# A change to a kernel

A Trainium2 kernel in raw Bass for eight cores. Each change is traced through the code before it is run; then its result is given, and at the end why.

## The inputs

The reference program's inputs, by name, type and shape, before any split over the cores:

~~~text
L0_attn_x: float32 [4, 1024, 128]
L0_attn_ln_w: float32 [128]
L0_attn_ln_b: float32 [128]
L0_attn_W_in: float32 [128, 512]
L0_attn_conv_w: float32 [256, 1, 4]
L0_attn_conv_b: float32 [256]
L0_attn_W_xproj: float32 [256, 136]
L0_attn_W_dt: float32 [8, 256]
L0_attn_b_dt: float32 [256]
L0_attn_A_log: float32 [256, 64]
L0_attn_D: float32 [256]
L0_attn_W_out: float32 [256, 128]
L0_ffn_wqkv: float32 [2, 128, 1536]
L0_ffn_q_scale: float32 [2, 64]
L0_ffn_k_scale: float32 [2, 64]
L0_ffn_wo: float32 [2, 512, 128]
L0_ffn_ln_g: float32 [2, 128]
L0_ffn_ln_b: float32 [2, 128]
L0_ffn_w1: float32 [2, 128, 682]
L0_ffn_b1: float32 [2, 682]
L0_ffn_w2: float32 [2, 341, 128]
L0_ffn_b2: float32 [2, 128]
L0_c: float32 [4, 128]
L0_wmod: float32 [128, 768]
~~~

## The kernel

This version passes the check below. Parts that the changes do not touch are left out, as marked.

~~~python
from contextlib import ExitStack
import numpy as np
import concourse.bass as bass
from concourse import mybir
F32 = mybir.dt.float32
BF16 = mybir.dt.bfloat16
ALU = mybir.AluOpType
ACT = mybir.ActivationFunctionType
AX = mybir.AxisListType.X
P = 128
BATCHES = 4
CORES = 8
# ... lines 13 to 15 left out
NC2 = L // BANK
# ... lines 17 to 22 left out
GRP = 32
NG = 2 * NS // GRP
LAYERS = 2
HEADS = 8
DH = 64
WIN = 64
PAIRS = HEADS // 2
INNER = HEADS * DH
HID = int(D * 4 * 2 / 3)
FB = 3
FROWS = [min(P, HID - P * f) for f in range(FB)]
OWN = 9 * WIN
REACH = LAYERS * (WIN + 2)
HALO = 4
LIVE = OWN + HALO
WARM = L - LIVE
OFF = L - OWN
LW = LIVE // NC2
KEPT = L - OWN
assert OWN - REACH + HALO >= KEPT and LIVE % NC2 == 0
AW = OWN + WIN
CW = AW // NC2
A0 = L - AW
NWIN = OWN // WIN
# ... lines 47 to 52 stand in the diff
TILES = BANK // P
T_BLOCKS = 4
T_PAIRS = T_BLOCKS // 2
# ... lines 56 to 72 left out
LN2 = float(np.log(2.0))
NORM_SHIFT = 20
# ... lines 75 to 82 left out
    def wait(self, k=None):
        self.eng.wait_ge(self.sem, self.k if k is None else k)
FFN_IN_ATTN = {7: [("wo", 0, 0)], 8: [("dev", 0, 0)], 9: [("var", 0, 0)], 11: [("norm", 0, 0)]}
FFN_BETWEEN = [[("ag", 0, 0), ("wo", 1, 0), ("ag", 0, 1), ("ag", 0, 2), ("dev", 1, 0), ("w2", 0, 0), ("var", 1, 0)],
# ... lines 87 to 96 stand in the diff
W2_BANKS = (3, 5)
def row_banks(ch, f, last):
    return (0, 1) if f == 1 and (ch == 0 or last) else (6, 7)
VECS = {"ln_w": 1, "ln_b": 1, "c": 1, "flag": 1, "conv_b": HALVES, "D": HALVES, "qk": 4 * LAYERS,
        "ln_g": LAYERS, "ln_b2": LAYERS, "b2": LAYERS, "b1": 2 * FB * LAYERS}
def adaln_block(nc, x, vecs, W_in, conv_w, W_xproj, W_dt, A_log, W_out, wqkv, wo, w1, w2, wmod,
                k_ident, k_centre, k_heads, k_spread, k_mask, k_tables, out):
    b_rows = nc.dram_tensor("b_rows", (NS, L), F32, kind="Internal").ap()
    c_rows = nc.dram_tensor("c_rows", (NS, UPRIGHT), F32, kind="Internal").ap()
    with ExitStack() as ctx:
        def sb(name, shape, dt=F32):
            return ctx.enter_context(nc.sbuf_tensor(name, shape, dt))
        def sem(name):
            return ctx.enter_context(nc.semaphore(name))
        ps = ctx.enter_context(nc.psum_tensor("ps", [P, 8, BANK], F32))
        def banks(first, n=NC2, rows=slice(0, P)):
            return ps[rows, first:first + n, :].rearrange("p a b -> p (a b)")
        ident = sb("ident", [P, P])
        ident16 = sb("ident16", [P, P], BF16)
        centre = sb("centre", [P, P])
        mean_col = sb("mean_col", [P, 1])
        ln_var = sb("ln_var", [P, NC2, CWIN])
        rstd = sb("rstd", [P, NC2, CWIN])
        minus_half = sb("minus_half", [P, 1])
        xT = sb("xT", [P, L])
        hres = sb("hres", [P, L])
        hf = sb("hf", [P, AW])
        lnA = sb("lnA", [P, L])
        lnB = sb("lnB", [P, L])
        fin = sb("fin", [P, AW])
        mod = sb("mod", [P, 6])
        gate = sb("gate", [P, 2])
        gtmp = sb("gtmp", [P, 2, 2])
        silu_c = sb("silu_c", [P, 1])
        vec_s = sb("vec_s", [P, sum(VECS.values())])
        at, col = {}, 0
        for name, width in VECS.items():
            at[name], col = vec_s[:, col:col + width], col + width
# ... lines 135 to 142 stand in the diff
        used = [0]
        def carve(n):
            a = arena[:, used[0]:used[0] + n]
            used[0] += n
            assert used[0] <= ARENA, used[0]
            return a
        def carve3(a, n):
            return carve(a * n).rearrange("p (a n) -> p a n", a=a)
        zs = carve3(HALVES, LIVE)
        zt = carve3(T_BLOCKS, DI)
        gated_t = carve3(T_BLOCKS, DI)
        up_C = [carve3(HALVES, UPRIGHT) for _ in range(2)]
        turned_C = [carve(2 * DI) for _ in range(TURNS)]
        xn = carve(L + TAPS - 1)
        w_in = carve(2 * DI)
        w_taps = carve3(TAPS, P)
        conv_cols = carve(TAPS)
        A = carve3(HALVES, NS)
        w_x = carve3(HALVES, RANK + 2 * NS)
# ... lines 162 to 193 left out
        first_weights = sb("first_weights", [P, 3 * INNER + 2 * INNER + PAIRS * D + 2 * HID + FB * D + 4 * AW])
# ... lines 195 to 198 left out
        weights = [layer_weights(take_first), layer_weights(carve)]
        w_qkv, w_rot, w_1 = ([w[k] for w in weights] for k in ("qkv", "rot", "1"))
        w_o = [w["o"].rearrange("p (a n) -> p a n", a=PAIRS) for w in weights]
        w_2 = [w["2"].rearrange("p (a n) -> p a n", a=FB) for w in weights]
        tables = [w["tables"].rearrange("p (a n) -> p a n", a=4) for w in weights]
        hs = carve(AW)
        fs = carve(AW)
        gbuf = carve3(FB, CW)
        abuf = carve3(FB, CW)
        qbd = carve(PAIRS * (NWIN + 1) * P).rearrange("p (a w n) -> p a w n", a=PAIRS, w=NWIN + 1)
        kT = carve3(PAIRS, AW)
        vtok = carve3(NWIN, INNER)
# ... lines 211 to 222 stand in the diff
        srec = carve3(2, PAIRS)
        fdev, fsq = lnB[:, 0:CW], lnB[:, BANK:BANK + CW]
        names = """consts_in mod_in mamba_in attn_in silu_c mod_ps mod_sb consts_ok prep_ok a_ok
            x_in ln_dev ln_sq ln_var_ps ln_eps ln_rstd ln_bc ln_kept hres_ok xn_ok xi_ps conv_ok xc_ps z_ps u_ok zs_ok
            dtr_ps dtr_ok bc_ps bc_ok b_out c_out c_in dt_ps sp_abs sp_y series_ok sp_ok du_ok up_free up_acc
# ... lines 228 to 234 stand in the diff
            vec_step act_step pool_step pool_series marks""".split()
        s = {n: sem(n) for n in names}
        b_in = [sem(f"b_in{k}") for k in range(ROWS_B)]
        norm_loads = [(centre[:], k_centre), (xT[:], x)]
        mod_loads = [(vec_s[:], vecs), (wmod_s, wmod), (ident[:], k_ident)]
# ... lines 240 to 261 left out
        def _(sp):
# ... lines 263 to 270 left out
            sp.dma_start(heads[:], k_heads).then_inc(s["consts_in"], 16)
# ... lines 272 to 290 left out
            for l in range(LAYERS):
                sp.wait_ge(s["v_ok"], ATILES * (l + 1) + 2)
                sp.dma_start(vtok[0:WIN, 1:NWIN:2, :], vtok[WIN:P, 0:NWIN - 1:2, :]).then_inc(s["v_moved"], 16)
                sp.dma_start(vtok[WIN:P, 1:NWIN:2, :], vtok[0:WIN, 2:NWIN:2, :]).then_inc(s["v_moved"], 16)
            for ch, (c0, c1) in enumerate(FCOLS):
                sp.wait_ge(s["end_ok"], ch + 1)
                sp.dma_start(out[:, c0 - WIN:c1 - WIN], xT[:, A0 + c0:A0 + c1]).then_inc(s["stored"], 16)
            sp.wait_ge(s["stored"], 16 * NC2)
        @block.tensor
        def _(pe):
# ... lines 301 to 305 left out
            def on_all_rows(bank, ch, width, tiles):
                for t in range(tiles):
                    mm = pe.matmul(ps[:, bank, t * width:(t + 1) * width],
                                   rstd[0:width, ch, t:t + 1].broadcast_to([width, P]), ident[0:width, 0:width],
# ... lines 310 to 321 left out
            def ln_roots(q):
                for ch in range(NC2):
                    pe.wait_ge(s["ln_rstd"], NC2 * q + ch + 1)
# ... lines 325 to 331 stand in the diff
            pe.wait_ge(s["silu_c"], 1)
            for j in range(6):
# ... lines 334 to 340 left out
            for ch in range(NC2):
                pe.wait_ge(s["xn_ok"], ch + 1)
                pe.matmul(ps[:, 2 + ch, :], w_in[:, P:DI], chunk(xn, ch, first=TAPS - 1), start=True, stop=True)\
                    .then_inc(s["xi_ps"], 1)
            for ch in range(NC2):
                for k in range(TAPS):
                    mm = pe.matmul(ps[:, ch, :], w_taps[:, k, :], chunk(xn, ch, first=k),
# ... lines 348 to 384 left out
            for b in range(T_BLOCKS):
                for m in range(HALVES):
                    mm = pe.matmul(ps[:, 5, b * NS:(b + 1) * NS], u[:, m, T0 + b * P:T0 + (b + 1) * P],
                                   w_x[:, m, RANK + NS:], start=(b == 0 and m == 0), stop=(m == HALVES - 1),
                                   skip_group_check=True)
# ... lines 390 to 414 left out
            def sum_pair(G, k):
                pe.wait_ge(s["ht_ok"], T_PAIRS * G + k + 1)
                pe.matmul(ps[:, k, :], ident[:], turned_C[(T_PAIRS * G + k) % TURNS], start=False, stop=False,
                          skip_group_check=True).then_inc(s["yt_acc"], 1)
            def sum_upright(G):
                pe.wait_ge(s["hc_ok"], G + 1)
                pe.wait_ge(s["dbu_ok"], min(G + 5, NS))
                pe.matmul(ps[:, UP_BANK, 0:HALVES * UPRIGHT], ident[:], up_C[G % 2].rearrange("p a n -> p (a n)"),
                          start=False, stop=False, skip_group_check=True).then_inc(s["y_up"], 1)
# ... lines 424 to 434 left out
            for k in range(T_PAIRS):
                pe.wait_ge(s["gated_t"], k + 1)
                for b in range(2):
                    for m in range(HALVES):
                        mm = pe.transpose(ps[:, 7 - 4 * k, m * DI + b * P:m * DI + (b + 1) * P],
                                          gated_t[:, 2 * k + b, m * P:(m + 1) * P], ident[:])
# ... lines 441 to 449 left out
            deviations(lambda ch: chunk(xT, ch, CW, A0), [(s["x1_ok"], ch + 1) for ch in range(NC2)])
            ln_variances(2)
            ln_roots(2)
# ... lines 453 to 459 stand in the diff
                pe.matmul(ps[:, st % 2, 0:c1 - c0], w_qkv[l][:, col:col + P], hs[:, c0:c1], start=True, stop=True)
                pe.matmul(ps[:, 2 + st % 2, 0:c1 - c0], w_rot[l][:, col:col + P], hs[:, c0:c1],
                          start=True, stop=True).then_inc(s["qk_ps"], 1)
            def values(l, t):
                n = ATILES * l + t
                pe.wait_ge(s["v_ok"], n + 1)
# ... lines 466 to 476 stand in the diff
                for w in range(max(ch * CWIN, 1), (ch + 1) * CWIN):
# ... lines 478 to 499 stand in the diff
                          skip_group_check=True)
                for hp in range(PAIRS):
                    mm = pe.matmul(ps[:, n % 2, hp * P:(hp + 1) * P], qbd[:, hp, w + 1, :],
                                   kT[:, hp, w * WIN:(w + 2) * WIN], start=False, stop=True, skip_group_check=True)
                mm.then_inc(s["sim_ps"], 1)
            def turn(l, w):
# ... lines 506 to 508 left out
                for hp in range(PAIRS):
                    mm = pe.transpose(ps[:, 2 + n % 2, hp * P:(hp + 1) * P], pr[:, n % 2, hp * P:(hp + 1) * P], ident[:])
                mm.then_inc(s["pt_ps"], 1)
            def weigh(l, w):
# ... lines 513 to 522 left out
                mm.then_inc(s["o_ps"], 1)
            def ffn(l, what, ch, f):
                K = NC2 * l + ch
                c0, c1 = FCOLS[ch]
                width = c1 - c0
                if what == "wo":
                    pe.wait_ge(s["o_ok"], NWIN * l + c1 // WIN)
# ... lines 530 to 535 left out
                if what == "dev":
# ... lines 537 to 539 left out
                    pe.matmul(ps[:, 5, 0:width], centre[:], fs[:, c0:c1], start=True, stop=True).then_inc(s["f_dev"], 1)
                if what == "var":
                    pe.wait_ge(s["f_sq"], K + 1)
                    pe.wait_ge(s["f_kept"], K + 1)
                    variances(5, fsq, 0, WIN, width // WIN).then_inc(s["f_var"], 1)
                if what == "norm":
                    pe.wait_ge(s["f_rstd"], K + 1)
                    on_all_rows(5, ch, WIN, width // WIN).then_inc(s["f_bc"], 1)
                if what == "ag":
                    rows, o = FROWS[f], f * P
# ... lines 550 to 557 left out
                    pe.matmul(ps[0:rows, a_bank, 0:width], w_1[l][:, o:o + rows], fin[:, c0:c1], start=True, stop=True)
                    pe.matmul(ps[0:rows, g_bank, 0:width], w_1[l][:, HID + o:HID + o + rows], fin[:, c0:c1],
                              start=True, stop=True).then_inc(s["ag_ps"], 1)
                if what == "w2":
                    for k, rows in enumerate(FROWS):
                        pe.wait_ge(s["ff_ok"], FB * K + k + 1)
                        mm = pe.matmul(ps[:, W2_BANKS[ch], 0:width], w_2[l][0:rows, k, :], abuf[0:rows, k, 0:width],
                                       start=(k == 0), stop=(k == FB - 1))
                    mm.then_inc(s["w2_ps"], 1)
            pe.wait_ge(s["attn_in"], 32)
            pe.wait_ge(s["consts_in"], 16)
            pe.wait_ge(s["ident16_ok"], 1)
            for l in range(LAYERS):
                pe.wait_ge(weights_in[l], 16 * N_LOADS)
                pe.wait_ge(weights_ok[l], N_SCALED)
# ... lines 573 to 583 stand in the diff
                    for piece in FFN_IN_PROJ.get(st, ()):
                        if l:
                            ffn(l - 1, *piece)
                scores(l, 0)
                for g in range(NWIN + 3):
# ... lines 589 to 592 left out
                    for piece in FFN_IN_ATTN.get(g, ()):
# ... lines 594 to 598 left out
                    for j in LATE_INV_AT.get(g, ()):
                        inverse(l, PAIRS + j)
# ... lines 601 to 606 left out
        def _(act):
            own = Steps(act, s["act_step"])
            def ln_squares(q):
                width, tiles = LN_TILES[q]
                for ch in range(NC2):
                    act.wait_ge(s["ln_dev"], NC2 * q + ch + 1)
                    act.activation(lnB[:, ch * BANK:ch * BANK + width * tiles], ps[:, 4 + ch, 0:width * tiles],
                                   ACT.Square).then_inc(s["ln_sq"], 1)
            def ln_eps(q):
                width, tiles = LN_TILES[q]
                for ch in range(NC2):
                    act.wait_ge(s["ln_var_ps"], NC2 * q + ch + 1)
                    act.activation(ln_var[0:width, ch, 0:tiles], ps[0:width, 6 + ch, 0:tiles], ACT.Identity,
                                   bias=epsv[0:width, 0:1]).then_inc(s["ln_eps"], 1)
# ... lines 621 to 626 left out
            for m, src, ready in ((1, u[:, 1, :], (s["conv_ok"], 1)), (0, banks(0), (s["xc_ps"], NC2))):
                act.wait_ge(*ready)
                act.activation(u[:, m, :], src, ACT.Silu, bias=at["conv_b"][:, m:m + 1]).then_inc(s["u_ok"], 1)
# ... lines 630 to 634 left out
            def rows_copy(ch):
                act.wait_ge(s["bc_ps"], ch + 1)
                act.copy(bc[:, ch * BANK:(ch + 1) * BANK], ps[:, 4 + ch, :]).then_inc(s["bc_ok"], 1)
            for m in range(HALVES):
# ... lines 639 to 642 left out
                act.activation(spY[:, m, :], spY[:, m, :], ACT.Exp, scale=-1.0).then_inc(s["sp_y"], 1)
            act.wait_ge(s["sp_y"], HALVES)
            table(act, LOG)
            for m in range(HALVES):
                act.activation(spL[:, m, :], spY[:, m, :], ACT.Ln, bias=epsv[:, 1:2]).then_inc(s["sp_ok"], 1)
            act.wait_ge(s["z_ps"], 1)
            act.copy(zt.rearrange("p a n -> p (a n)"), banks(6)).then_inc(s["zs_ok"], 1)
# ... lines 650 to 653 left out
            act.copy(C_cols.rearrange("p a n -> p (a n)"), ps[:, 5, 0:T_BLOCKS * NS]).then_inc(s["ct_ok"], 1)
            def decays(G, m):
                if G:
                    act.wait_ge(s["h_ok"], HALVES * (G - 1) + m + 1)
                act.activation(decay(m), steps[:, m, :], ACT.Exp, scale=A[:, m, G:G + 1]).then_inc(s["da_ok"], 1)
            def turned_outputs(G, k):
# ... lines 660 to 664 left out
                for b in range(2):
                    o = act.activation(turned_C[n % TURNS][:, b * DI:(b + 1) * DI], bank[:, b * DI:(b + 1) * DI], ACT.Copy,
                                       scale=C_cols[:, 2 * k + b, G:G + 1])
# ... lines 668 to 690 left out
            act.copy(zs[:, :, UPRIGHT:UPRIGHT + 2 * P], ps[:, 7, :].rearrange("p (a n) -> p a n", a=HALVES))\
                .then_inc(s["gated"], 1)
            ln_squares(2)
            ln_eps(2)
# ... lines 695 to 728 stand in the diff
                act.wait_ge(s["prob_ok"], n + 1)
                for hp in range(PAIRS):
                    cols = slice(hp * P, (hp + 1) * P)
                    e = act.activation(ex[:, n % 2, cols], ps[:, n % 2, cols], ACT.Exp, bias=nmax[:, n % 2, hp:hp + 1],
                                       scale=qinv[:, w + 1, hp:hp + 1])
                e.then_inc(s["exp_ok"], 1)
            def turned(l, w):
                n = NWIN * l + w
                act.wait_ge(s["pt_ps"], n + 3)
                act.wait_ge(s["o_ps"], n + 1)
                act.copy(pT[:, n % 2, :], ps[:, 2 + n % 2, :]).then_inc(s["pt_ok"], 1)
            def ffn(l, what, ch, f):
                K = NC2 * l + ch
                width = FCOLS[ch][1] - FCOLS[ch][0]
                if what == "dev":
                    act.wait_ge(s["f_dev"], K + 1)
                    act.activation(fsq[:, 0:width], ps[:, 5, 0:width], ACT.Square).then_inc(s["f_sq"], 1)
                if what == "var":
                    act.wait_ge(s["f_var"], K + 1)
                    tiles = width // WIN
                    act.activation(ln_var[0:WIN, ch, 0:tiles], ps[0:WIN, 5, 0:tiles], ACT.Identity,
                                   bias=epsv[0:WIN, 0:1]).then_inc(s["f_eps"], 1)
                if what == "ag":
                    rows = FROWS[f]
# ... lines 753 to 755 left out
                    act.activation(gbuf[0:rows, f, 0:width], ps[0:rows, row_banks(ch, f, l == LAYERS - 1)[1], 0:width],
                                   ACT.Gelu, bias=b1s[0:rows, l, 1, f:f + 1]).then_inc(s["g_ok"], 1)
            def prepare_weights(l, part):
                if part == 0:
                    act.wait_ge(weights_in[l], 16 * N_LOADS)
                if part < 2:
                    act.copy(head_halves(w_rot[l])[:, :, part, :], head_halves(w_qkv[l])[:, :, 1 - part, :])\
                        .then_inc(weights_ok[l], 1)
                else:
                    t = part - 2
                    act.activation(tables[l][:, t, :], tables[l][:, t, :], ACT.Copy, scale=qv[:, l, t:t + 1])\
                        .then_inc(weights_ok[l], 1)
            for name in ("v_ok", "sq_ok", "exp_ok", "pt_ok"):
# ... lines 769 to 782 stand in the diff
                        if l:
# ... lines 784 to 796 stand in the diff
                        table(act, GELU)
                    for piece in FFN_IN_ATTN.get(g, ()):
# ... lines 799 to 805 left out
        def _(dve):
            own = Steps(dve, s["vec_step"])
            def ln_cols(q, ch):
                width, tiles = LN_TILES[q]
                return slice(ch * BANK, ch * BANK + width * tiles)
# ... lines 811 to 815 left out
            def ln_end(q, dst, scale, shift, inc, off=0, chunks=range(NC2)):
                width, tiles = LN_TILES[q]
                n = width * tiles
                for ch in chunks:
                    cols = ln_cols(q, ch)
# ... lines 821 to 829 left out
                    else:
                        dve.tensor_scalar(part, lnA[:, cols], scale, shift, ALU.mult, ALU.add).then_inc(s[inc], 1)
# ... lines 832 to 866 left out
            dve.tensor_copy(ident16[:], ident[:]).then_inc(s["ident16_ok"], 1)
# ... lines 868 to 883 left out
            dve.tensor_copy(dtr[0:RANK], banks(2, rows=slice(0, RANK))).then_inc(s["dtr_ok"], 1)
# ... lines 885 to 974 left out
            for ch in range(NC2):
                cols = slice(WARM + ch * LW, WARM + (ch + 1) * LW)
                dve.wait_ge(s["mix_ps"], ch + 1)
                dve.scalar_tensor_tensor(xT[:, cols], ps[:, 4 + ch, 0:LW], gate[:, 0:1], xT[:, cols],
                                         ALU.mult, ALU.add).then_inc(s["x1_ok"], 1)
            ln_keep(2)
            dve.sem_inc(s["halves_ok"], 2)
            for name in ("k_ok", "f_out", "o_ok"):
                dve.sem_inc(s[name], 1)
            dve.memset(hs[DH:P, 0:1], 0.0)
            def shift(ch):
                c0, c1 = ch * CW, (ch + 1) * CW
# ... lines 987 to 1010 stand in the diff
                if k == 1:
                    own.wait()
                    own.done(dve.tensor_tensor(t, t, y, ALU.mult))
                if k == 2:
                    own.wait()
                    own.done(dve.scalar_tensor_tensor(y, t, -3.0, y, ALU.add, ALU.mult))
# ... lines 1017 to 1037 stand in the diff
                dve.wait_ge(s["qcol_ps"], NC2 * l + ch + 1)
                w0, w1 = max(ch * CWIN, 1), (ch + 1) * CWIN
                own.done(dve.tensor_copy(qinv[:, w0:w1, :], ps[:, 4 + ch, (w0 - ch * CWIN) * PAIRS:CWIN * PAIRS]
                                         .rearrange("p (w a) -> p w a", a=PAIRS)))
            def scaled(l, f):
# ... lines 1043 to 1049 stand in the diff
                n = NWIN * l + w
                dve.wait_ge(s["sim_ps"], n + 1)
                m = nmax[:, n % 2, :]
# ... lines 1053 to 1066 left out
            def head_out(l, w):
                dve.wait_ge(s["o_ps"], NWIN * l + w + 3)
                dve.tensor_copy(oT[:, :, w * WIN:(w + 1) * WIN],
                                ps[:, 4, 0:PAIRS * WIN].rearrange("p (a i) -> p a i", i=WIN)).then_inc(s["o_ok"], 1)
            def ffn(l, what, ch, f):
                K = NC2 * l + ch
                c0, c1 = FCOLS[ch]
                width = c1 - c0
                if what == "wo":
                    dve.wait_ge(s["wo_ps"], K + 1)
                    dve.tensor_tensor(hf[:, c0:c1], hf[:, c0:c1], ps[:, WO_BANKS[ch], 0:width], ALU.add).then_inc(s["attn_ok"], 1)
# ... lines 1078 to 1080 left out
                    dve.tensor_copy(fs[DH:P, a:b], hf[DH:P, a - 1:b - 1]).then_inc(s["fs_ok"], 1)
# ... lines 1082 to 1092 left out
                if what == "ag":
                    rows = FROWS[f]
# ... lines 1095 to 1098 left out
                    dve.scalar_tensor_tensor(abuf[0:rows, f, 0:width],
                                             ps[0:rows, row_banks(ch, f, l == LAYERS - 1)[0], 0:width],
                                             b1s[0:rows, l, 0, f:f + 1], gbuf[0:rows, f, 0:width], ALU.add, ALU.mult)\
                        .then_inc(s["ff_ok"], 1)
                if what == "w2":
                    dve.wait_ge(s["w2_ps"], K + 1)
                    dve.scalar_tensor_tensor(hf[:, c0:c1], ps[:, W2_BANKS[ch], 0:width], at["b2"][:, l:l + 1], hf[:, c0:c1],
# ... lines 1106 to 1109 left out
                    else:
                        dve.scalar_tensor_tensor(xT[:, A0 + c0:A0 + c1], hf[:, c0:c1], gate[:, 1:2],
                                                 xT[:, A0 + c0:A0 + c1], ALU.mult, ALU.add).then_inc(s["end_ok"], 1)
            for ch in range(NC2):
                ln_end(2, hf, mod[:, 4:5], mod[:, 3:4], "batch_ok", off=WIN, chunks=(ch,))
                dve.wait_ge(s["batch_ok"], ch + 1)
# ... lines 1116 to 1126 stand in the diff
                    if st == QUERY_NORMS_AT + 1:
                        query_norms(l, 0)
                    for piece in FFN_IN_PROJ.get(st, ()):
                        if l:
                            ffn(l - 1, *piece)
# ... lines 1132 to 1147 stand in the diff
                        query_norms(l, 1)
                    for j in LATE_INV_AT.get(g, ()):
                        scaled(l, PAIRS + j)
                    for piece in FFN_IN_ATTN.get(g, ()):
# ... lines 1152 to 1160 left out
        def _(pool):
# ... lines 1162 to 1166 left out
                                       minus_half[0:width, 0:1].broadcast_to([width, tiles]), ALU.pow)\
                        .then_inc(s["ln_rstd"], 1)
# ... lines 1169 to 1175 stand in the diff
            pool.wait_ge(weights_in[0], 16 * N_LOADS)
            for a in range(2):
# ... lines 1178 to 1218 left out
            pool.memset(kT[:, :, 0:WIN - HALO], 0.0)
            pool.memset(qbd, 0.0).then_inc(s["qbd_ok"], 1)
            layer_norm(2)
            pool.sem_inc(s["raw_ok"], 2)
# ... lines 1223 to 1232 stand in the diff
                    q0, rows, win = FCOLS[ch][0], slice(0, DH), "p (w i) -> p w i"
                    pool.wait_ge(s["qbd_ok"], 1)
                    pool.tensor_tensor(qbd[rows, hp, q0 // WIN:c1 // WIN, 0:WIN],
                                       qcos[rows, st % 2, q0 - c0:c1 - c0].rearrange(win, i=WIN),
                                       qsin[rows, st % 2, q0 - c0:c1 - c0].rearrange(win, i=WIN), ALU.add)\
                        .then_inc(s["raw_ok"], 1)
            def probs(l, w):
                n = NWIN * l + w
                pool.wait_ge(s["rsum_ok"], n + 1)
                pool.wait_ge(s["pt_ps"], n + 1)
                pool.tensor_tensor(pr[:, n % 2, :].rearrange("p (a j) -> p a j", j=P),
                                   ex[:, n % 2, :].rearrange("p (a j) -> p a j", j=P),
                                   srec[:, n % 2, :].unsqueeze(2).broadcast_to([P, PAIRS, P]),
# ... lines 1246 to 1272 left out
def columns(v):
    return np.ascontiguousarray(v.reshape(-1, P).T)
def packed_vectors(a, batch, part):
    half = DH // 2
    qk = []
    for l in range(LAYERS):
        for name in ("L0_ffn_q_scale", "L0_ffn_k_scale"):
            v = a[name][l]
            qk += [np.tile(v, 2), np.tile(np.concatenate([v[half:], v[:half]]), 2)]
    b1 = np.zeros((LAYERS, 2, FB, P), np.float32)
    for p in range(2):
        for f, rows in enumerate(FROWS):
            b1[:, p, f, :rows] = a["L0_ffn_b1"][:, p * HID + f * P:p * HID + f * P + rows]
    named = {"ln_w": a["L0_attn_ln_w"], "ln_b": a["L0_attn_ln_b"], "c": a["L0_c"][batch],
             "flag": np.full(P, float(part > 0), np.float32), "conv_b": a["L0_attn_conv_b"],
             "D": a["L0_attn_D"], "qk": np.stack(qk), "ln_g": a["L0_ffn_ln_g"],
             "ln_b2": a["L0_ffn_ln_b"], "b2": a["L0_ffn_b2"], "b1": b1}
    return np.concatenate([columns(named[n]) for n in VECS], 1)
# ... lines 1291 to 1302 stand in the diff
    prev = np.where(j >= i, np.float32(0), no)
    usual, first = np.concatenate([prev, own], 1), np.concatenate([np.full_like(own, no), own], 1)
    mask = np.stack([np.concatenate([usual if part else first] * PAIRS, 1), np.concatenate([usual] * PAIRS, 1)], 1)
    mask = np.concatenate([mask, mask], 0).astype(np.float32)
    half = np.arange(0, DH, 2, dtype=np.float32)
    freq = np.float32(1.0) / np.float32(10000.0) ** (half / np.float32(DH))
    t = np.arange(AW, dtype=np.float32) + (part * (L - OWN) - WIN)
    angle = t[:, None] * freq[None, :]
    base = (half + np.float32(0.4 * DH)) / np.float32(1.4 * DH)
    power = (t - L // 2) / np.float32(WIN // 2)
    scale = base[None, :] ** power[:, None]
    angle, scale = (np.concatenate([a, a], 1).T for a in (angle, scale))
    sign = np.where(np.arange(DH) < DH // 2, -1.0, 1.0).astype(np.float32)[:, None]
    cos, sin = np.cos(angle), np.sin(angle) * sign
    tables = np.stack([cos * scale * 8, sin * scale * 8, cos / scale, sin / scale], 1)
    tables = np.concatenate([tables, tables], 0).astype(np.float32)
    return {"k_ident": ident, "k_centre": centre, "k_heads": heads, "k_spread": spread, "k_mask": mask,
# ... lines 1320 to 1330 left out
    for core in range(CORES):
# ... lines 1332 to 1345 left out
    for core in range(CORES):
# ... lines 1347 to 1353 left out
~~~

## The check

Each version is built for the chip and then run in the instruction-level simulator with its race detector on. The run must end, and the outputs must be finite and agree with the reference within bounds. A version can fail by a data race, a semaphore race, a deadlock, NaN or inf, wrong values, a read of memory that it has not written, or a refusal by the build. The simulator fills memory that was never written with NaN and refuses most reads of bytes that still belong to an earlier tile.

## Change 1, to the kernel above

~~~diff
--- before.py
+++ after.py
@@ -47,6 +47,7 @@
 CWIN = CW // WIN
 ATILES = AW // P
 BLOCKS = 2 * PAIRS
+SQUARES = 2 * PAIRS
 STEPS = NC2 * BLOCKS
 CCOLS = [(WIN - HALO, CW), (CW, AW)]
 FCOLS = [(WIN, CW), (CW, AW)]
@@ -87,10 +88,11 @@
                [("ag", 0, 0), ("wo", 1, 0), ("ag", 0, 1), ("dev", 1, 0), ("ag", 0, 2), ("var", 1, 0), ("w2", 0, 0)]]
 FFN_IN_PROJ = {0: [("norm", 1, 0)], 1: [("ag", 1, 0)], 3: [("ag", 1, 1)], 4: [("ag", 1, 2)], 6: [("w2", 1, 0)]}
 VALUES_AT = {8: (0, 1), 9: (2,), 10: (3,), 11: (4,)}
-ACT_NORM_AT = {8: 0, 11: 1, 12: 2}
-DVE_NORM_AT = {9: (0, 1), 10: (2, 3), 11: (4,), 12: (5,)}
+ACT_NORM_AT = 8
+DVE_NORM_AT = {9: (0, 1), 10: (2, 3)}
 QUERY_NORMS_AT = 12
-INV_AT = (13, 14, 15, 16)
+INV_AT = {12: (0, 1), 13: (2, 3)}
+SCALED_AT = {13: (0, 1), 14: (2, 3)}
 LATE_INV_AT = {1: range(0, 4)}
 PREPARE_AT = range(11, 17)
 WO_BANKS = (5, 4)
@@ -135,8 +137,8 @@
         qv = at["qk"].rearrange("p (l a) -> p l a", a=4)
         b1s = at["b1"].rearrange("p (l a f) -> p l a f", a=2, f=FB)
         epsv = sb("epsv", [P, 4])
-        heads = sb("heads", [P, BLOCKS, 3 * GRP])
-        unhead = sb("unhead", [P, BLOCKS, P], BF16)
+        heads = sb("heads", [P, 2, GRP])
+        unhead = sb("unhead", [P, P])
         mask = sb("mask", [P, 2, BANK], BF16)
         ARENA = 35700
         arena = sb("arena", [P, ARENA])
@@ -211,12 +213,11 @@
         oT = carve3(PAIRS, OWN)
         qcos = carve3(2, CW)
         qsin = carve3(2, CW)
-        qsq = carve3(2, CW)
+        qsq = carve3(SQUARES, CW)
         ex, pT, pr = (carve3(2, BANK) for _ in range(3))
         nlog = carve(CW)
         ninv = carve(CW)
         nrest = carve(CW)
-        nparts = carve(CW // 2).bitcast(BF16)
         nmax = carve3(2, PAIRS)
         qinv = carve3(NWIN + 1, PAIRS)
         ssum = carve3(2, PAIRS)
@@ -228,7 +229,7 @@
             ct_ps ct_ok dbu_ok dbp_ok tail_ok da_ok h_ok hc_ok y_acc ht_ps ht_ok yt_acc y_up silu_z gated gated_t back_ps gated_up
             mix_ps x1_ok batch_ok
             ident16_ok qbd_ok w0_in w1_in w0_ok w1_ok hs_ok v_ps v_ok v_moved qk_ps sq_ok ss_ps halves_ok raw_ok
-            norm_log norm_exp norm_min norm_hi norm_rest norm_mid norm_ok inv_ps qcol_ps q_ok k_ok
+            norm_log norm_exp norm_min inv_ps qcol_ps q_ok k_ok
             sim_ps max_ok exp_ok sum_ok rsum_ok prob_ok pt_ps pt_ok o_ps o_ok wo_ps attn_ok fs_ok
             f_dev f_sq f_kept f_var f_eps f_rstd f_bc f_norm f_in ag_ps g_ok ff_ok w2_ps f_out
             end_ok stored
@@ -325,7 +326,7 @@
                     on_all_rows(6 + ch, ch, *LN_TILES[q]).then_inc(s["ln_bc"], 1)
             def chunk(ap, ch, width=BANK, first=0):
                 return ap[:, first + ch * width:first + (ch + 1) * width]
-            for name in ("ss_ps", "pt_ps", "o_ps"):
+            for name in ("pt_ps", "o_ps"):
                 pe.sem_inc(s[name], 2)
             deviations(lambda ch: chunk(xT, ch), [(s["x_in"], 16 * len(norm_loads))] * NC2)
             ln_variances(0)
@@ -453,7 +454,7 @@
             def project(l, st):
                 ch, j = st // BLOCKS, st % BLOCKS
                 c0, c1 = CCOLS[ch]
-                col = (j % 2) * INNER + (j // 2) * P
+                col = (j // PAIRS) * INNER + (j % PAIRS) * P
                 if j == 0:
                     pe.wait_ge(s["hs_ok"], NC2 * l + ch + 1)
                 pe.wait_ge(s["halves_ok"], STEPS * l + st + 1)
@@ -466,11 +467,15 @@
                 pe.matmul(ps[:, 6 + n % 2, :], hs[:, t * P:(t + 1) * P], w_qkv[l][:, 2 * INNER:],
                           start=True, stop=True).then_inc(s["v_ps"], 1)
             def norms(l, st):
-                ch, j = st // BLOCKS, st % BLOCKS
-                pe.wait_ge(s["sq_ok"], STEPS * l + st + 3)
+                ch, kind = st // BLOCKS, st % BLOCKS // PAIRS
+                first = st - st % PAIRS
+                pe.wait_ge(s["sq_ok"], STEPS * l + first + PAIRS + 2)
                 width = CCOLS[ch][1] - CCOLS[ch][0]
-                pe.matmul(ps[0:3 * GRP, 4 + ch, 0:width], heads[:, j, :], qsq[:, st % 2, 0:width],
-                          start=(j == 0), stop=(j == BLOCKS - 1)).then_inc(s["ss_ps"], 1)
+                for hp in range(PAIRS):
+                    mm = pe.matmul(ps[hp * GRP:(hp + 1) * GRP, 4 + ch, 0:width], heads[:, kind, :],
+                                   qsq[:, (first + hp) % SQUARES, 0:width], start=(kind == 0), stop=(kind == 1),
+                                   skip_group_check=True)
+                mm.then_inc(s["ss_ps"], 1)
             def query_norms(l, ch):
                 pe.wait_ge(s["norm_min"], NC2 * l + ch + 1)
                 c0 = CCOLS[ch][0]
@@ -478,22 +483,25 @@
                     cols = slice(w * WIN - c0, (w + 1) * WIN - c0)
                     for h in range(2):
                         mm = pe.matmul(ps[h * DH:(h + 1) * DH, 4 + ch, w % CWIN * PAIRS:(w % CWIN + 1) * PAIRS],
-                                       ninv[0:2 * BLOCKS, cols], ident[0:2 * BLOCKS, h:2 * BLOCKS:4],
+                                       ninv[:, cols], ident[:, h:P:GRP],
                                        start=True, stop=True)
                 mm.then_inc(s["qcol_ps"], 1)
             def inverse(l, f):
                 ch, hp = f // PAIRS, f % PAIRS
-                pe.wait_ge(s["norm_ok"], NC2 * l + ch + 1)
+                pe.wait_ge(s["norm_min"], NC2 * l + ch + 1)
+                rows = slice(hp * GRP, (hp + 1) * GRP)
                 if f > 1:
                     pe.wait_ge(s["k_ok"], NC2 * PAIRS * l + f)
                 else:
                     pe.wait_ge(s["v_ok"], ATILES * (l + 1) + 2)
                 width = CCOLS[ch][1] - CCOLS[ch][0]
-                pe.matmul(ps[:, 6 + f % 2, 0:width], unhead[0:3 * GRP, 2 * hp + 1, :], nparts[0:3 * GRP, 0:width],
+                pe.matmul(ps[:, 6 + f % 2, 0:width], unhead[rows, :], ninv[rows, 0:width],
                           start=True, stop=True).then_inc(s["inv_ps"], 1)
             def scores(l, w):
                 n = NWIN * l + w
                 pe.wait_ge(s["exp_ok"], n + 1)
+                if w < 2:
+                    pe.wait_ge(s["halves_ok"], STEPS * l + STEPS - 2 + n % 2 + 3)
                 if (w + 1) % CWIN in (0, 1):
                     pe.wait_ge(s["k_ok"], PAIRS * (NC2 * l + (w + 1) // CWIN + 1) + 1)
                 pe.matmul(ps[:, n % 2, :], ident16[:], mask[:, min(w, 1), :], start=True, stop=False,
@@ -573,11 +581,11 @@
                 for st in range(STEPS + 1):
                     if st < STEPS:
                         project(l, st)
-                    if st in INV_AT:
-                        inverse(l, st - min(INV_AT))
+                    for f in INV_AT.get(st, ()):
+                        inverse(l, f)
                     for t in VALUES_AT.get(st, ()):
                         values(l, t)
-                    if st >= 1:
+                    if st and st % PAIRS == 0:
                         norms(l, st - 1)
                     if st == QUERY_NORMS_AT:
                         query_norms(l, 0)
@@ -695,34 +703,26 @@
             def squares(l, st):
                 n = STEPS * l + st
                 act.wait_ge(s["qk_ps"], n + 1)
-                act.wait_ge(s["ss_ps"], n + 1)
+                if n >= SQUARES:
+                    act.wait_ge(s["ss_ps"], (n - SQUARES) // PAIRS + 1)
                 width = CCOLS[st // BLOCKS][1] - CCOLS[st // BLOCKS][0]
-                act.activation(qsq[:, st % 2, 0:width], ps[:, st % 2, 0:width], ACT.Square).then_inc(s["sq_ok"], 1)
+                act.activation(qsq[:, st % SQUARES, 0:width], ps[:, st % 2, 0:width], ACT.Square).then_inc(s["sq_ok"], 1)
             def value_copy(l, t):
                 n = ATILES * l + t
                 act.wait_ge(s["v_ps"], n + 1)
                 act.copy(vtok[:, 2 * t, :], ps[:, 6 + n % 2, :]).then_inc(s["v_ok"], 1)
-            def norm_piece(l, ch, k):
+            def norm_roots(l, ch):
                 K, width = NC2 * l + ch, CCOLS[ch][1] - CCOLS[ch][0]
-                rows = slice(0, 3 * GRP)
-                if k == 0:
-                    act.wait_ge(s["ss_ps"], STEPS * l + BLOCKS * (ch + 1) + 2)
-                    if K:
-                        act.wait_ge(s["norm_ok"], K)
-                    act.activation(nlog[rows, 0:width], ps[rows, 4 + ch, 0:width], ACT.Ln, scale=float(2 ** NORM_SHIFT),
-                                   bias=epsv[rows, 2:3]).then_inc(s["norm_log"], 1)
-                    act.wait_ge(s["norm_log"], K + 1)
-                    act.activation(ninv[rows, 0:width], nlog[rows, 0:width], ACT.Exp, scale=-0.5,
-                                   bias=epsv[rows, 3:4]).then_inc(s["norm_exp"], 1)
-                if k == 1:
-                    act.wait_ge(s["norm_min"], K + 1)
-                    if ch:
-                        act.wait_ge(s["inv_ps"], PAIRS * (NC2 * l + 1))
-                    act.copy(nparts[rows, 0:width], ninv[rows, 0:width]).then_inc(s["norm_hi"], 1)
-                if k == 2:
-                    act.wait_ge(s["norm_rest"], K + 1)
-                    rows = slice(0, 2 * GRP)
-                    act.copy(nparts[rows, 0:width], nrest[rows, 0:width]).then_inc(s["norm_mid"], 1)
+                act.wait_ge(s["ss_ps"], 2 * (K + 1))
+                if K:
+                    act.wait_ge(s["norm_min"], K)
+                    act.wait_ge(s["qcol_ps"], K)
+                    act.wait_ge(s["inv_ps"], PAIRS * K)
+                act.activation(nlog[:, 0:width], ps[:, 4 + ch, 0:width], ACT.Ln, scale=float(2 ** NORM_SHIFT),
+                               bias=epsv[:, 2:3]).then_inc(s["norm_log"], 1)
+                act.wait_ge(s["norm_log"], K + 1)
+                act.activation(ninv[:, 0:width], nlog[:, 0:width], ACT.Exp, scale=-0.5,
+                               bias=epsv[:, 3:4]).then_inc(s["norm_exp"], 1)
             def exps(l, w):
                 n = NWIN * l + w
                 act.wait_ge(s["max_ok"], n + 1)
@@ -769,14 +769,14 @@
                 act.sem_inc(s[name], 2)
             for l in range(LAYERS):
                 for st in range(STEPS + 1):
-                    if st == min(ACT_NORM_AT):
+                    if st == ACT_NORM_AT:
                         table(act, LOG_EXP)
                     if st < STEPS:
                         squares(l, st)
                     for t in VALUES_AT.get(st, ()):
                         value_copy(l, t)
-                    if st in ACT_NORM_AT:
-                        norm_piece(l, 0, ACT_NORM_AT[st])
+                    if st == ACT_NORM_AT:
+                        norm_roots(l, 0)
                     if l + 1 < LAYERS and st in PREPARE_AT:
                         prepare_weights(l + 1, st - min(PREPARE_AT))
                     for piece in FFN_IN_PROJ.get(st, ()):
@@ -784,13 +784,9 @@
                             ffn(l - 1, *piece)
                 for g in range(NWIN + 3):
                     if g == 0:
-                        norm_piece(l, 1, 0)
-                    if g == 1:
-                        norm_piece(l, 1, 2)
+                        norm_roots(l, 1)
                     if g < NWIN:
                         exps(l, g)
-                    if g == 0:
-                        norm_piece(l, 1, 1)
                     if 2 <= g < NWIN + 2:
                         turned(l, g - 2)
                     if g == NWIN + 2:
@@ -987,24 +983,25 @@
                 dve.tensor_copy(hs[0:DH, c0:c1], hf[0:DH, c0:c1])
                 c0 = max(c0, 1)
                 dve.tensor_copy(hs[DH:P, c0:c1], hf[DH:P, c0 - 1:c1 - 1]).then_inc(s["hs_ok"], 1)
+            def second_heads(n):
+                return n // BLOCKS * PAIRS + min(n % BLOCKS, PAIRS) if n > 0 else 0
             def halves(l, st):
                 ch, j = st // BLOCKS, st % BLOCKS
                 n = STEPS * l + st
-                t = 2 * (j % 2)
+                t = 2 * (j // PAIRS)
                 c0, c1 = CCOLS[ch]
                 if st == 0:
                     dve.wait_ge(weights_ok[l], N_SCALED)
                 dve.wait_ge(s["sq_ok"], n + 3)
                 dve.wait_ge(s["raw_ok"], n + 1)
-                if st % 2 == 0 and n:
-                    dve.wait_ge(s["q_ok"], n // 2)
+                if second_heads(n - 1) > 0:
+                    dve.wait_ge(s["q_ok"], second_heads(n - 1))
                 dve.tensor_tensor(qcos[:, st % 2, 0:c1 - c0], ps[:, st % 2, 0:c1 - c0], tables[l][:, t, c0:c1], ALU.mult)
                 dve.tensor_tensor(qsin[:, st % 2, 0:c1 - c0], ps[:, 2 + st % 2, 0:c1 - c0], tables[l][:, t + 1, c0:c1],
                                   ALU.mult).then_inc(s["halves_ok"], 1)
             def norm_piece(l, ch, k):
                 K, width = NC2 * l + ch, CCOLS[ch][1] - CCOLS[ch][0]
-                rows = slice(0, 3 * GRP)
-                x, y, t = ps[rows, 4 + ch, 0:width], ninv[rows, 0:width], nrest[rows, 0:width]
+                x, y, t = ps[:, 4 + ch, 0:width], ninv[:, 0:width], nrest[:, 0:width]
                 if k == 0:
                     dve.wait_ge(s["norm_exp"], K + 1)
                     own.done(dve.tensor_tensor(t, x, y, ALU.mult))
@@ -1017,21 +1014,13 @@
                 if k == 3:
                     own.wait()
                     dve.tensor_scalar(y, y, -0.5, 1e12, ALU.mult, ALU.min).then_inc(s["norm_min"], 1)
-                if k == 4:
-                    dve.wait_ge(s["norm_hi"], K + 1)
-                    dve.tensor_tensor(t, y, nparts[rows, 0:width], ALU.subtract).then_inc(s["norm_rest"], 1)
-                if k == 5:
-                    third = slice(GRP, 2 * GRP)
-                    dve.wait_ge(s["norm_mid"], K + 1)
-                    dve.tensor_tensor(nparts[third, 0:width], nrest[third, 0:width], nparts[third, 0:width],
-                                      ALU.subtract).then_inc(s["norm_ok"], 1)
             def second_head(l, st):
                 ch, j = st // BLOCKS, st % BLOCKS
                 q0, (c0, c1) = FCOLS[ch][0], CCOLS[ch]
                 rows, win = slice(DH, P), "p (w i) -> p w i"
                 dve.wait_ge(s["qbd_ok"], 1)
                 dve.wait_ge(s["halves_ok"], STEPS * l + st + 3)
-                dve.tensor_tensor(qbd[rows, j // 2, q0 // WIN:c1 // WIN, WIN:],
+                dve.tensor_tensor(qbd[rows, j, q0 // WIN:c1 // WIN, WIN:],
                                   qcos[rows, st % 2, q0 - c0:c1 - c0].rearrange(win, i=WIN),
                                   qsin[rows, st % 2, q0 - c0:c1 - c0].rearrange(win, i=WIN), ALU.add).then_inc(s["q_ok"], 1)
             def query_norms(l, ch):
@@ -1043,7 +1032,7 @@
                 ch, hp = f // PAIRS, f % PAIRS
                 c0, c1 = CCOLS[ch]
                 dve.wait_ge(s["inv_ps"], NC2 * PAIRS * l + f + 1)
-                dve.wait_ge(s["raw_ok"], STEPS * l + ch * BLOCKS + 2 * hp + 4)
+                dve.wait_ge(s["raw_ok"], STEPS * l + ch * BLOCKS + PAIRS + hp + 3)
                 kk = kT[:, hp, c0:c1]
                 dve.tensor_tensor(kk, kk, ps[:, 6 + f % 2, 0:c1 - c0], ALU.mult).then_inc(s["k_ok"], 1)
             def row_max(l, w):
@@ -1116,11 +1105,11 @@
                 shift(ch)
             for l in range(LAYERS):
                 for st in range(STEPS + 1):
-                    if st in INV_AT:
-                        scaled(l, st - min(INV_AT))
+                    for f in SCALED_AT.get(st, ()):
+                        scaled(l, f)
                     if st < STEPS:
                         halves(l, st)
-                    if st % 2:
+                    if 0 < (st - 1) % BLOCKS + 1 <= PAIRS and st:
                         second_head(l, st - 1)
                     for k in DVE_NORM_AT.get(st, ()):
                         norm_piece(l, 0, k)
@@ -1132,16 +1121,12 @@
                 for g in range(NWIN + 3):
                     if g == 0:
                         row_max(l, 0)
-                    if g == 1:
-                        norm_piece(l, 1, 4)
                     if 1 <= g <= NWIN:
                         row_sum(l, g - 1)
                         row_rec(l, g - 1)
                     if g == 0:
                         for k in range(4):
                             norm_piece(l, 1, k)
-                    if g == 1:
-                        norm_piece(l, 1, 5)
                     if g + 1 < NWIN:
                         row_max(l, g + 1)
                     if g == min(LATE_INV_AT):
@@ -1169,7 +1154,7 @@
             pool.memset(minus_half[:], -0.5).then_inc(s["pool_step"], 1)
             pool.wait_ge(s["pool_step"], 1)
             pool.wait_ge(s["mod_in"], 16 * len(mod_loads))
-            pool.dma_start(unhead[0:3 * GRP], k_spread).then_inc(s["attn_in"], 16)
+            pool.dma_start(unhead[:], k_spread).then_inc(s["attn_in"], 16)
             pool.dma_start(mask[:], k_mask).then_inc(s["attn_in"], 16)
             for q in range(2):
                 layer_norm(q)
@@ -1223,10 +1208,10 @@
             pool.sem_inc(s["prob_ok"], 2)
             def raw(l, st):
                 ch, j = st // BLOCKS, st % BLOCKS
-                hp, n = j // 2, STEPS * l + st
+                hp, n = j % PAIRS, STEPS * l + st
                 c0, c1 = CCOLS[ch]
                 pool.wait_ge(s["halves_ok"], n + 3)
-                if j % 2:
+                if j >= PAIRS:
                     pool.tensor_tensor(kT[:, hp, c0:c1], qcos[:, st % 2, 0:c1 - c0], qsin[:, st % 2, 0:c1 - c0], ALU.add)\
                         .then_inc(s["raw_ok"], 1)
                 else:
@@ -1291,12 +1276,12 @@
 def constants(part):
     ident = np.eye(P, dtype=np.float32)
     centre = ident - np.float32(1.0 / P)
-    heads = np.zeros((P, BLOCKS, 3 * GRP), np.float32)
-    for j in range(BLOCKS):
-        for h in range(2):
-            for r in range(3):
-                heads[h * DH:(h + 1) * DH, j, r * GRP + 2 * j + h] = 1.0
-    spread = np.ascontiguousarray(heads.transpose(2, 1, 0))
+    heads = np.zeros((P, 2, GRP), np.float32)
+    spread = np.zeros((P, P), np.float32)
+    for h in range(2):
+        for kind in range(2):
+            heads[h * DH:(h + 1) * DH, kind, 2 * kind + h] = 1.0
+        spread[2 + h::GRP, h * DH:(h + 1) * DH] = 1.0
     no = np.float32(-1.0e30)
     i, j = np.arange(WIN)[:, None], np.arange(WIN)[None, :]
     own = np.where(j <= i, np.float32(0), no)
~~~

### Trace

1. Hunks in order.
 - Constants: `SQUARES` = 8. `ACT_NORM_AT`, `DVE_NORM_AT`, `INV_AT` and `SCALED_AT` are rescheduled.
 - `heads` becomes [128, 2, 32] fp32 and `unhead` [128, 128] fp32.
 - `qsq` goes from 2 to 8 slots of CW and `nparts` goes. Five norm semaphores go.
 - `ss_ps` loses its initial 2. `project` takes queries at j 0..3 and keys at j 4..7.
 - PE `norms` becomes four 32-row matmuls per kind into bank 4+ch. `query_norms` and `inverse` read `ninv` in fp32. `scores` gains a `halves_ok` wait.
 - ACT `squares` uses eight slots, and `norm_roots` replaces the three pieces.
 - DVE `halves`, `second_head` and `scaled` take new counts. Pieces 4 and 5 go.
 - Pool `raw` follows the new j. Both host constants are rebuilt.

2. Numbers. OWN = 576, AW = 640, CW = 320, CWIN = 5, NWIN = 9, ATILES = 5, BLOCKS = 8, STEPS = 16. CCOLS = (60,320),(320,640), so widths are 260 and 320.

3. Space: does the grown arena fit? `qsq` adds 1920 words and `nparts` frees 160, a net 1760 words.
 - With D = 128, the printed attention carves come to: second layer weights 6698, `hs`/`fs` 1280, `gbuf`/`abuf` 1920, `qbd` 5120, `kT` 2560, `vtok` 4608, `oT` 2304.
 - Then `qcos`/`qsin` 1280, `qsq` 2560, `ex`/`pT`/`pr` 3072, norms 960, small tiles 64. The sum is 32426 of 35700.
 - Where `used[0]` stands before them is in left-out lines. The printed lines show room but do not settle it. `qbd` and `kT`, which Pool clears early, lie before `qsq` and do not move.

4. `heads` and `norms`. `heads[h*64:(h+1)*64, kind, 2*kind+h] = 1`, and the output rows are hp*32..hp*32+31.
 - Row 32hp+h holds the query sum and row 32hp+2+h the key sum. The other 28 rows receive zeros.
 - Kind 0 has `start` and kind 1 does not. Does one pair's start wipe another's? The Trainium skill's PSUM page puts the clear at bank × 32-partition quadrant, and each hp owns one quadrant. Kind 1 adds where kind 0 set bits.
 - The four column tiles touch disjoint partitions of one bank, which the page allows.
 - Nothing else starts in bank 4 between st 4 and 8, nor in bank 5 between st 12 and 16. In layer 1 `norm` (st 0) and `w2` (st 6) use bank 5 earlier. DVE's read of `w2` precedes halves 7 and later, which `project` needs before `sq_ok` can reach the count for st 11.

5. Counts of `norms`. At PE st 4 the call is `norms(l,3)`: first = 0, wait `sq_ok` 16l+6, that is the initial 2 plus squares 0..3. St 8: first = 4, wait 10. St 16: first = 12, wait 18. There are four `ss_ps` per layer.
 - `squares` n = 8 waits `ss_ps` 1 (slots 0..3 read), n = 12 waits 2, n = 16 waits 3, n = 31 waits 6. Each slot's old reader is covered.
 - `norm_roots` waits 2(K+1): 2, 4, 6, 8, which match.

6. Are all 128 rows valid for Ln and Exp? All quadrants are written over the width, so no stale PSUM row is read. Zero rows take the Ln of `epsv[:, 2:3]`; unused zero rows also existed before. The line that fills `epsv` is left out. DVE's final `min` with 1e12 keeps `ninv` finite, so identity products make no NaN.

7. `query_norms`: `ident[:, h:P:GRP]` selects columns h, 32+h, 64+h, 96+h, which is four columns = PAIRS. Output column hp is `ninv[32hp+h]`, the query row.
 - `inverse`: `spread[2+h::32, h*64:(h+1)*64]` on rows 32hp..32hp+31 broadcasts key row 32hp+2+h. Both operands are fp32 and start at the same partition. The TensorE page lists starts 0/32/64/96, so hp = 3 at 96 is legal.
 - Different row tiles of one tiling mode may not write one bank and quadrant at one time. f = 0 and 1 use banks 6 and 7. f = 2 returns to bank 6 behind `k_ok` 8l+2, the initial 1 plus scaled 0.

8. `inverse` against `values`: `inverse(0)` and `(1)` wait `v_ok` 5(l+1)+2, all five copies, the last at ACT st 11. PE issues them at st 12, after `values` at st 11. Banks 6 and 7 are clear.

9. Cycle check around st 8..14.
 - PE st 8: project 8 (halves 6), values 0 and 1, norms. ACT st 8: squares 8, two copies, then roots on `ss_ps` 2. DVE pieces fall at st 9 and 10.
 - PE st 12 needs `norm_min` 2l+1, issued at DVE st 10. DVE st 13 `scaled(0,1)` needs `inv_ps` 8l+1 and 8l+2, both from PE st 12.
 - PE st 13 `inverse(2,3)` needs scaled 0 and 1, which come before halves 13. DVE st 14 scales 2 and 3. No loop closes.

10. `second_head` condition: st 1..4 and 9..12 give blocks 0..3 and 8..11. St 0 gives (-1)%8+1 = 8 and is skipped, as is st 16.
 - `halves` n must wait for second head n-2. `second_heads(1)` = 1 at n = 2, 4 at n = 5, 4 at n = 9, 5 at n = 10, 8 at n = 16, 9 at n = 18. Each was issued one step before, so there is neither a reuse race nor self-blocking.
 - Pool's reads are covered by `raw_ok` n+1 with initial 2.

11. `scaled`: wait 16l+8ch+4+hp+3. Raw block 4+hp of ch completes at 2+16l+8ch+5+hp, the same number. `raw` puts keys at j≥4 with hp = j%4, and `project`'s column matches. The table index `2*(j//PAIRS)` selects the key tables for j 4..7.

12. `scores`: scaled 3 now comes before halves 14 and 15, so `k_ok` no longer covers banks 0 and 1. Can a score overwrite a projection unread?
 - `STEPS * l + STEPS - 2 + n % 2 + 3`: bank 0 waits 16l+17 (halves 14 done), bank 1 waits 16l+18 (halves 15). Layer 1 has n = 9 for w = 0: bank 1, count 18.
 - `halves` itself waits for `squares` of that block, so ACT's read is covered too. Queries are covered through `raw_ok` and DVE's earlier second heads. Banks 2 and 3 are rewritten by `turn` only after probabilities, which follow halves 15.

13. Reuse of `ninv` at K = 1: `norm_min` 1, `qcol_ps` 1, `inv_ps` 4, all issued by PE st 13, before roots at g 0. K = 2 asks for 2 and 8, the 8 from layer 0's late inverses. `nlog` is safe because `norm_min` follows `norm_exp`.
 - Late inverses wait `norm_min` 2l+2 from DVE g 0. PE's order of `query_norms(l,1)` is in left-out lines.

14. Loads: `unhead` and `k_spread` are both [128, 128] fp32, still 16 on `attn_in`, and PE waits 32. No printed line still waits on the removed semaphores.

15. Weighing: no printed fault is found. The riskiest new access is the score write into bank 0 or 1 while halves 14 or 15 could still be reading, and the new `halves_ok` wait closes it. What remains open is the arena's starting offset. The forecast is a pass.

Verdict before the run: it passes the check (chance of passing: 83 in 100).

### Result

The version passed the check. It also gave the right result on a Trainium2 chip.

## Why change 1 passed

A near version failed with a data race:

~~~text
RaceCondition: Single-core race (core 0)
READ(arena) without proper synchronization with prior op WRITE(arena) which is Activation instruction #419, but this READ is only synchronized with Activation instructions through #418.
Prior Instruction I-3319 : ACT Activation wait:S[qk_ps]>=4 out=[dt.float32@arena_set+26730:[[35700, 128], [1, 260]]] in=[dt.float32@ps_set+512:[[4096, 128], [1, 260]], 0, 1, 0] func=ActivationFunctionType.Square  update:S[sq_ok]++1
[cut]
~~~

From that version to this one:

~~~diff
--- before.py
+++ after.py
@@ -470,5 +470,5 @@
                 ch, kind = st // BLOCKS, st % BLOCKS // PAIRS
                 first = st - st % PAIRS
-                pe.wait_ge(s["sq_ok"], STEPS * l + first + PAIRS)
+                pe.wait_ge(s["sq_ok"], STEPS * l + first + PAIRS + 2)
                 width = CCOLS[ch][1] - CCOLS[ch][0]
                 for hp in range(PAIRS):
@@ -501,4 +501,6 @@
                 n = NWIN * l + w
                 pe.wait_ge(s["exp_ok"], n + 1)
+                if w < 2:
+                    pe.wait_ge(s["halves_ok"], STEPS * l + STEPS - 2 + n % 2 + 3)
                 if (w + 1) % CWIN in (0, 1):
                     pe.wait_ge(s["k_ok"], PAIRS * (NC2 * l + (w + 1) // CWIN + 1) + 1)
~~~

The easiest place to break was the batched sum of squares. PE now reads four `qsq` slots at once, and `sq_ok` starts at 2 because ACT runs `act.sem_inc(s[name], 2)`. The rule comes from the code: a wait must count that start as well as the writers it needs. For layer 0, `first` = 0, `STEPS * l + first + PAIRS + 2` is 6, which is the start plus squares 0 to 3.

The near version waited for 4, which squares 0 and 1 already meet. PE was still ordered after square 2 by another route: `project` of step 4 waits `halves_ok` 5, so `halves` 2 is done, and that waits `sq_ok` 5. Square 3 had nothing.

The message agrees. Its writer waits `qk_ps` 4, reads bank 1 (`ps_set+512`) over 260 columns and writes `arena_set+26730`: square 3, slot 3. ACT is covered only through #418, and the write is #419. The part of the message shown does not print the reader; in the printed code only the `hp` = 3 matmul of `norms` reads that slot. The other line that differs, the `halves_ok` wait in `scores`, guards PSUM banks 0 and 1 and has no part in this fault.

In the kernel before the change each step waited `STEPS * l + st + 3`, the start plus every square through its own. The chip run with the right count gave the right result; no chip run of the short count is shown.

The trace in hindsight. The forecast was right. Step 5 decided it: 6, 10 and 18 each contain the initial 2.

False steps:
- Step 1, "Five norm semaphores go": four go, `norm_hi`, `norm_rest`, `norm_mid` and `norm_ok`. In the same step, `second_head` takes no new count: its waits stay, and only its `qbd` index and the condition for calling it change.
- Step 10, "Each was issued one step before": for n = 9 the second head was issued five steps before, and for n = 16 at step 12 of layer 0, with that layer's attention in between.
- Step 12, "bank 1, count 18": for layer 1 it is 34.

Step 3's open starting offset is settled by the near version's message: its carves before `qsq` come to 25770, plus 3 × 320 is 26730, so they start at 0. Step 6 (`epsv`) and step 13 (PE's order of `query_norms(l,1)`) rested on left-out lines; the pass agrees with both.

To carry over. When a consumer is batched so that one wait covers several producers, recount the wait from the semaphore's starting value to the last producer read, and do not count on another wait that orders only some of them.
